# A change to a kernel

A Trainium2 kernel in raw Bass. Each change is traced through the code before it is run; then its result is given, and at the end why.

## The inputs

The reference program's inputs, by name, type and shape:

~~~text
L0_attn_x: float32 [8, 2048, 512]
L0_attn_A: float32 [64, 64]
L0_attn_dt_A: float32 []
L0_attn_B_w: float32 [64, 512]
L0_attn_B_b: float32 [64]
L0_attn_C_w: float32 [64, 512]
L0_attn_C_b: float32 [64]
L0_attn_D_w: float32 [512, 64]
L0_attn_D_b: float32 [512]
L0_attn_conv_w: float32 [512, 1, 3]
L0_attn_conv_b: float32 [512]
L0_attn_gate_w: float32 [1024, 512]
L0_attn_gate_b: float32 [1024]
L0_attn_ln_in_g: float32 [512]
L0_attn_ln_in_b: float32 [512]
L0_attn_ln_st_g: float32 [64]
L0_attn_ln_st_b: float32 [64]
L0_ffn_W: float32 [512, 512]
L0_ffn_b: float32 [512]
L0_ffn_V_r: float32 [512, 32]
L0_ffn_C: float32 [512, 32]
~~~

## The kernel

This version passes the check below. Parts that the changes do not touch are left out, as marked.

~~~python
from contextlib import ExitStack
import numpy as np
import concourse.bass as bass
from concourse import mybir
ALU = mybir.AluOpType
ACT = mybir.ActivationFunctionType
F32 = mybir.dt.float32
I32 = mybir.dt.int32
AX_X = mybir.AxisListType.X
P = 128
B = 8
T = 2048
H = 512
S = 64
R = 32
KH = H // P
CT = 64
NC = T // CT
TOK = B * CT
NJ = TOK // P
BJ = B // NJ
EPS = 1e-5
SQUARINGS = 20
TERMS = 12
OUT = ["out_even", "out_odd"]
VEC = ["ln_g", "ln_b", "conv_w0", "conv_w1", "conv_w2", "conv_b", "gate_b", "in_gate_b", "ffn_b", "D_b"]
SMALL = {"A": (0, S), "AT": (S, S), "st_g": (2 * S, 1), "st_b": (2 * S + 1, 1), "C_b": (2 * S + 2, 1),
# ... lines 28 to 37 stand in the diff
            return ctx.enter_context(nc.sbuf_tensor(name, shape, dt))
        def sem(name):
            return ctx.enter_context(nc.semaphore(name))
        ident = sb("ident", [P, P])
        gateT = sb("gateT", [P, KH, 2 * H])
        WT = sb("WT", [P, KH, H])
        VT = sb("VT", [R, H])
        CrT = sb("CrT", [R, H])
        BT = sb("BT", [P, KH, S])
        CwT = sb("CwT", [P, KH, S])
        DT = sb("DT", [S, H])
        vec = sb("vec", [P, len(VEC), KH])
        small = sb("small", [S, SMALL_W])
# ... lines 51 to 57 stand in the diff
        XX = sb("XX", [S, 2, S])
        mask = sb("mask", [S, SQUARINGS])
        pick = sb("pick", [S, SQUARINGS])
        AC = sb("AC", [S, S])
        M = sb("M", [S, S])
        M2 = sb("M2", [32, 2, S])
        st_b_wide = sb("st_b_wide", [S, P])
        xa = sb("xa", [P, NJ, H])
        xc = sb("xc", [P, NJ, H])
        stats = sb("stats", [P, NJ, 6])
        mv = sb("mv", [P, NJ, 2])
        ln = sb("ln", [P, 8, NJ])
        z = sb("z", [P, NJ, H])
        y = sb("y", [P, KH, B, CT + 2])
        halo = sb("halo", [P, KH, B, 2, NC])
        xnT = sb("xnT", [P, KH, TOK])
        xnorm = [sb(f"xnorm{p}", [P, KH, TOK]) for p in range(2)]
        xg = sb("xg", [P, KH, TOK])
# ... lines 76 to 81 stand in the diff
        wsq = sb("wsq", [P, NJ, S])
        ssq = sb("ssq", [P, 3, NJ])
        wr = sb("wr", [P, NJ, S])
        ys = sb("ys", [S, TOK])
        sgT = sb("sgT", [P, KH, TOK])
# ... lines 87 to 91 left out
        banks = [ctx.enter_context(nc.psum_tensor(f"bank{n}", [P, TOK], F32)) for n in range(8)]
        scanP = banks[0]
        tbank = {}
        for n, (what, k, _) in enumerate(T_USERS):
            tbank[what, k] = banks[1 + n % 2]
        mbank = {}
# ... lines 98 to 107 stand in the diff
        vcol = {n: i for i, n in enumerate(VEC)}
        def v_(name, k):
            return vec[:, vcol[name], k:k + 1]
        def sm(name):
            a, w = SMALL[name]
            return small[:, a:a + w]
        def released(user, i):
            what, k = user
            return {
                "z": lambda: ("y_done", KH, i + 2, k + 1),
                "x": lambda: ("xnT_done", KH, i + 1, k + 1),
                "wr": lambda: ("ys_done", 1, i, 0),
                "o": lambda: ("o_done", NJ, i - 1, k + 1),
                "ffn": lambda: ("silu_done", KH, i, k + 1),
# ... lines 122 to 128 stand in the diff
            if middle:
                return "AFC"
            return {-2: "z", -1: "A", 0: "AF", NC - 1: "FC", NC: "C"}.get(i, "AFC" if 0 < i < NC else "")
        def wait_for(eng, name, per, n, k):
            v = n * per + k
            if isinstance(v, int) and v <= 0:
                return
            eng.wait_ge(s[name], v)
        def hold(eng):
            eng.sem_inc(s["held"], 1)
# ... lines 139 to 154 left out
        def _(sp):
            def load_x(dst, c, name):
# ... lines 157 to 178 stand in the diff
                for b in range(B):
                    sp.dma_start(dw[p][b:b + 1, :, :],
                                 dtok[CT * (b % BJ):CT * (b % BJ) + CT, b // BJ, :]).then_inc(s["d_in"], 16)
            def send_w(c, p):
                wait_for(sp, "w_ready", CT, c, CT)
# ... lines 184 to 192 left out
            def send_out(c, j):
                wait_for(sp, "o_done", NJ, c, j + 1)
                hold(sp)
                for b in range(BJ):
                    sp.dma_start(out[BJ * j + b, bass.ds(c * CT, CT), :],
                                 o[CT * b:CT * b + CT, j % 2, :]).then_inc(s[OUT[j % 2]], 16)
# ... lines 199 to 206 stand in the diff
                if "C" in parts:
                    send_w(i - 1, 1 - p)
                if "A" in parts and (middle or i + 2 < NC):
                    prefetch_xa(i + 2)
                if "C" in parts:
# ... lines 212 to 217 stand in the diff
                if "A" in parts:
                    send_d(i + 1, 1 - p)
# ... lines 220 to 228 left out
            for name in OUT:
                sp.wait_ge(s[name], 8 * B * NC)
# ... lines 231 to 237 stand in the diff
                nc.gpsimd.tensor_tensor(r[:], q[:], minus_half[0:B, 0:1], ALU.pow).then_inc(s["r_ready"], 1)
            def ln_op(n, k):
                mean, var = mv[:, :, 0], mv[:, :, 1]
                nm, a, r1, v2, r2, rr, bx, bz = (ln[:, a, :] for a in range(8))
                if k == 0:
                    wait_for(pool, "mv_done", NJ, n, NJ)
# ... lines 244 to 260 stand in the diff
                ][k]()
                ins.then_inc(s["ln_done"], 1)
            def state_scale(c, k):
                if k == 0:
                    wait_for(pool, "ssq_done", NJ, c, NJ)
                    hold(pool)
# ... lines 267 to 287 stand in the diff
                i = pool.snap(2 * pair)
                iteration(i, "AFC")
                iteration(i + 1, "AFC")
            iteration(NC - 2, "AFC")
            iteration(NC - 1, "FC")
            iteration(NC, "C")
# ... lines 294 to 308 stand in the diff
                wait_for(act, "zfill", KH, c + 1, k + 1)
                wait_for(act, "xnorm_done", KH, c - 1, k + 1)
                a_(y[:, k, :, 1:CT + 1], tbank["z", k][:].rearrange("p (b t) -> p b t", b=B),
                   ACT.Identity, bias=v_("ln_b", k), scale=v_("ln_g", k)).then_inc(s["y_done"], 1)
            def copy_halo(c):
                wait_for(act, "xnorm_done", KH, c, 0)
                nc.scalar.copy(y[:, :, :, 0:CT + 2:CT + 1],
                               halo[:, :, :, :, bass.ds(c, 1)].rearrange("p k b s o -> p k b (s o)")
                               ).then_inc(s["halo_y"], 1)
            def centre_tap(c, k):
                wait_for(act, "y_done", KH, c + 1, k + 1)
                wait_for(act, "xnorm_done", KH, c, k - 1)
                a_(cbank[k % 2][:].rearrange("p (b t) -> p b t", b=B), y[:, k, :, 1:CT + 1],
                   ACT.Identity, bias=v_("conv_b", k), scale=v_("conv_w1", k)).then_inc(s["t1_done"], 1)
            def copy_xnT(c, k):
                wait_for(act, "xfill", KH, c, k + 1)
                wait_for(act, "ffn_mm", KH, c, 0)
                nc.scalar.copy(xnT[:, k, :], tbank["x", k][:]).then_inc(s["xnT_done"], 1)
            def input_gate(c, m):
                wait_for(act, "ig_mm", KH, c, m + 1)
                a_(mbank["ig", m][:], mbank["ig", m][:], ACT.Sigmoid,
                   bias=v_("in_gate_b", m)).then_inc(s["igs_done"], 1)
            def copy_c(c, p):
# ... lines 332 to 337 stand in the diff
                a_(sigf[:, m % 2, :], mbank["ffn", m][:], ACT.Sigmoid,
                   bias=v_("ffn_b", m)).then_inc(s["sigf_done"], 1)
            def gate_sigmoid(c, m):
                wait_for(act, "gate_mm", KH, c, m + 1)
                a_(mbank["gate", m][:], mbank["gate", m][:], ACT.Sigmoid,
# ... lines 343 to 354 stand in the diff
                       scale=ssq[:, 2, j:j + 1]).then_inc(s["wr_done"], 1)
            def state_affine(c):
# ... lines 357 to 384 stand in the diff
                if C:
                    state_squares(i - 1)
# ... lines 387 to 394 left out
                    state_affine(i - 1)
                if F:
# ... lines 397 to 429 stand in the diff
            with act.Fori(1, NC // 2 - 1) as pair:
                i = act.snap(2 * pair)
# ... lines 432 to 437 left out
        def _(dve):
            done = [0]
            def link(ins):
                done[0] += 1
# ... lines 442 to 461 stand in the diff
                    wait_for(dve, "xa_in", 16 * B, n, 0)
# ... lines 463 to 475 stand in the diff
            link(V.tensor_reduce(absrow[0:1, 1:2], banks[7][0:1, 0:S], AX_X, ALU.max))
            dve.wait_ge(s["pe_setup"], 2)
            link(V.tensor_copy(absrow[:, 2:3], banks[7][0:S, 0:1]))
            link(V.tensor_scalar(mask[:], sm("pow"), absrow[:, 2:3], None, ALU.is_lt))
# ... lines 480 to 482 left out
            link(V.tensor_scalar(absrow[:, 4:5], absrow[:, 3:4], 1.0, None, ALU.min))
            link(V.tensor_scalar(As[:].rearrange("p a b -> p (a b)"), As[:].rearrange("p a b -> p (a b)"),
# ... lines 485 to 497 stand in the diff
                                       banks[7][0:S, 0:2 * S]))
            link(V.tensor_reduce(absrow[:, 5:6], XX[:, 0, :], AX_X, ALU.add))
            link(V.tensor_scalar(absrow[:, 6:7], absrow[:, 5:6], -1.0 / S, None, ALU.mult))
            link(V.tensor_scalar(AC[:], XX[:, 0, :], absrow[:, 6:7], None, ALU.add))
            link(V.tensor_scalar(M[:], AC[:], sm("st_g"), None, ALU.mult))
            link(V.tensor_scalar(st_b_wide[:], st_b_wide[:], sm("st_b"), None, ALU.mult))
# ... lines 504 to 525 stand in the diff
                    wait_for(dve, "halo_y", 1, c, 1)
                bank = cbank[k % 2][:].rearrange("p (b t) -> p b t", b=B)
                V.scalar_tensor_tensor(out=bank, in0=y[:, k, :, 0:CT], scalar=v_("conv_w0", k), in1=bank,
                                       op0=ALU.mult, op1=ALU.add).then_inc(s["conv_half"], 1)
            def right_tap(c, k, p):
                wait_for(dve, "conv_half", KH, c, k + 1)
                bank = cbank[k % 2][:].rearrange("p (b t) -> p b t", b=B)
                V.scalar_tensor_tensor(out=xnorm[p][:, k, :].rearrange("p (b t) -> p b t", b=B),
                                       in0=y[:, k, :, 2:CT + 2], scalar=v_("conv_w2", k), in1=bank,
                                       op0=ALU.mult, op1=ALU.add).then_inc(s["xnorm_done"], 1)
            def gated_x(c, m, p):
                wait_for(dve, "igs_done", KH, c, m + 1)
                if m == 0:
                    wait_for(dve, "b_mm", 1, c, 0)
# ... lines 540 to 551 stand in the diff
                                       in1=sigf[:, m % 2, :], op0=ALU.add, op1=ALU.mult
                                       ).then_inc(s["silu_done"], 1)
            def whole_gate(c, m, p):
                wait_for(dve, "gates_done", KH, c, m + 1)
                wait_for(dve, "silu_done", KH, c, m + 1)
                V.tensor_tensor(G[p][:, m, :], mbank["gate", m][:], G[p][:, m, :],
                                ALU.mult).then_inc(s["g_done"], 1)
# ... lines 559 to 562 left out
                V.tensor_tensor(ys[:], tbank["wr", 0][0:S, :], cT[p][:], ALU.mult).then_inc(s["ys_done"], 1)
# ... lines 564 to 568 left out
                V.scalar_tensor_tensor(out=sgT[:, m, :], in0=mbank["ssm", m][:], scalar=v_("D_b", m),
                                       in1=G[p][:, m, :], op0=ALU.add, op1=ALU.mult
                                       ).then_inc(s["sg_done"], 1)
            def add_x(c, j):
                wait_for(dve, "ofill", NJ, c, j + 1)
                wait_for(dve, OUT[j % 2], 8 * B, c, 16 * BJ * (j // 2))
                if j == 0:
                    wait_for(dve, "xc_in", 16 * B, c, 16 * B)
                V.tensor_tensor(o[:, j % 2, :], tbank["o", j][:], xc[:, j, :],
                                ALU.add).then_inc(s["o_done"], 1)
            def step(i, p, t):
# ... lines 580 to 584 left out
                V.scalar_tensor_tensor(out=w, in0=scanP[0:B, 0:S], scalar=r[:], in1=w,
                                       op0=ALU.mult, op1=ALU.add).then_inc(s["w_ready"], 1)
                wait_for(dve, "w_ready", CT, i, t + 1)
# ... lines 588 to 629 stand in the diff
                i = dve.snap(2 * pair)
# ... lines 631 to 636 left out
        def _(pe):
            mm = nc.tensor.matmul
            tp = nc.tensor.transpose
            def fill_z(c, k, i, middle):
                wait_for(pe, "z_done", NJ, c + 1, NJ)
                wait_bank(pe, T_USERS, "z", k, i, middle)
                for j in range(NJ):
                    ins = tp(tbank["z", k][:, P * j:P * j + P], z[:, j, P * k:P * k + P], ident[:])
                ins.then_inc(s["zfill"], 1)
            def fill_x(c, k, i, middle):
                wait_for(pe, "xn_done", NJ, c, NJ)
                wait_bank(pe, T_USERS, "x", k, i, middle)
# ... lines 649 to 667 stand in the diff
                    wait_bank(pe, M_USERS, "ffn", m, i, middle)
                ins = mm(mbank["ffn", m][:], WT[:, k, P * m:P * m + P], xnT[:, k, :],
# ... lines 670 to 672 left out
            def gate(c, m, k, p, i, middle):
# ... lines 674 to 679 left out
            def in_gate(c, m, k, p, i, middle):
                if k == 0:
                    wait_for(pe, "xnorm_done", KH, c, KH)
                    wait_bank(pe, M_USERS, "ig", m, i, middle)
                ins = mm(mbank["ig", m][:], gateT[:, k, H + P * m:H + P * m + P], xnorm[p][:, k, :],
# ... lines 685 to 699 stand in the diff
                    wait_bank(pe, M_USERS, "c", 0, i, middle)
                ins = mm(mbank["c", 0][0:S, :], CwT[:, k, :], xnorm[p][:, k, :],
                         start=(k == 0), stop=(k == KH - 1))
                if k == KH - 1:
                    ins.then_inc(s["c_mm"], 1)
            def ssm(c, m, i, middle):
                if m == 0:
                    wait_for(pe, "ys_done", 1, c, 1)
                wait_bank(pe, M_USERS, "ssm", m, i, middle)
                mm(mbank["ssm", m][:], DT[:, P * m:P * m + P], ys[:],
                   start=True, stop=True).then_inc(s["ssm_mm"], 1)
            def step(i, t):
                wait_for(pe, "wT_ready", CT, i, t + 1)
                hold(pe)
# ... lines 714 to 722 stand in the diff
            mm(banks[7][0:S, 0:1], ones[0:1, 0:S], absrow[0:1, 1:2], start=True, stop=True
               ).then_inc(s["pe_setup"], 1)
            for n in range(TERMS):
                pe.wait_ge(s["dve_setup"], SETUP_SERIES + n)
                mm(banks[7][0:S, 0:S], As[:, 1, :], XX[:, 0, :], start=True, stop=True
# ... lines 728 to 759 stand in the diff
                A, F, C = ("A" in parts), ("F" in parts), ("C" in parts)
# ... lines 761 to 790 stand in the diff
                i = pe.snap(2 * pair)
                iteration(i, 0, "AFC", True)
                iteration(i + 1, 1, "AFC", True)
# ... lines 794 to 803 stand in the diff
    from concourse.bass_utils import run_bass_kernel_spmd as _run
# ... lines 805 to 808 left out
    parts = {"ln_g": at["ln_in_g"], "ln_b": at["ln_in_b"], "conv_w0": conv[:, 0], "conv_w1": conv[:, 1],
             "conv_w2": conv[:, 2], "conv_b": at["conv_b"], "gate_b": at["gate_b"][:H],
             "in_gate_b": at["gate_b"][H:], "ffn_b": a["L0_ffn_b"], "D_b": at["D_b"]}
    vec = np.stack([blocks(parts[n]) for n in VEC], axis=1)
    powers = np.float32(2.0) ** np.arange(SQUARINGS, dtype=np.float32)
    halves = np.float32(0.5) ** np.arange(1, SQUARINGS + 1, dtype=np.float32)
    small = np.concatenate([
        at["A"], at["A"].T, at["ln_st_g"][:, None], at["ln_st_b"][:, None], at["C_b"][:, None],
        np.broadcast_to(at["dt_A"].reshape(1, 1), (S, 1)),
        np.broadcast_to(powers, (S, SQUARINGS)), np.broadcast_to(halves, (S, SQUARINGS))], axis=1)
# ... lines 819 to 824 left out
    held, args = {}, []
    for name, v in arrays.items():
        v = np.ascontiguousarray(v)
        held[f"in_{name}"] = v
        args.append(nc.dram_tensor(f"in_{name}", v.shape, mybir.dt.from_np(v.dtype), kind="ExternalInput").ap())
# ... lines 830 to 833 left out
~~~

## The check

Each version is built for the chip and then run in the instruction-level simulator with its race detector on. The run must end, and the outputs must be finite and agree with the reference within bounds. A version can fail by a data race, a semaphore race, a deadlock, NaN or inf, wrong values, a read of memory that it has not written, or a refusal by the build. The simulator fills memory that was never written with NaN and refuses most reads of bytes that still belong to an earlier tile.

## Change 1, to the kernel above

~~~diff
--- before.py
+++ after.py
@@ -28,10 +28,32 @@
          "dt": (2 * S + 3, 1), "pow": (2 * S + 4, SQUARINGS), "inv": (2 * S + 4 + SQUARINGS, SQUARINGS)}
 SMALL_W = 2 * S + 4 + 2 * SQUARINGS
 T_USERS = [("wr", 0, "C")] + [("z", k, "A") for k in range(KH)] + [("x", k, "A") for k in range(KH)] \
-    + [("o", j, "C") for j in range(NJ)]
-M_USERS = [("ffn", m, "F") for m in range(KH)] + [("gate", 0, "F")] + [("ssm", m, "C") for m in range(KH)] \
-    + [("gate", m, "F") for m in range(1, KH)] + [("ig", m, "A") for m in range(KH)] \
-    + [("b", 0, "A"), ("c", 0, "A")]
+    + [("o", j, "C") for j in range(NJ)] + [("d", 0, "A")]
+M_USERS = [("ffn", m, "F") for m in range(KH)] + [("ssm", m, "C") for m in range(KH)] \
+    + [("gate", m, "F") for m in range(3)] + [("ig", m, "A") for m in range(KH)] \
+    + [("b", 0, "A"), ("gate", 3, "F"), ("c", 0, "A")]
+PE_FFN = range(0, 16)
+PE_W = range(10, 14)
+PE_SSM = range(16, 20)
+PE_Z = (20, 20, 22, 22)
+PE_X = (27, 27, 29, 29)
+PE_GATE = (21, 23, 24, 25) + (26, 28, 30, 31) + (32, 33, 34, 35) + (56, 57, 58, 59)
+PE_O = range(30, 46)
+PE_IG = range(36, 52)
+PE_B = range(52, 56)
+PE_D = 57
+PE_C = range(60, 64)
+V_STATS = range(0, 4)
+V_AGGR = 4
+V_SILU = (5, 9, 13, 17)
+V_YS = 15
+V_SG = range(18, 22)
+V_CONV = range(23, 31)
+V_G = (31, 33, 37, 61)
+V_ADD = (35, 39, 43, 47)
+V_XG = (41, 45, 49, 53)
+POOL_RS = (5, 6, 7)
+POOL_LN = (8, 8, 9, 10, 11, 12, 13, 14, 15, 16, 16, 17)
 def build(nc, x, ident_d, gateT_d, WT_d, VT_d, CrT_d, BT_d, CwT_d, DT_d, vec_d, small_d, Bb_d, out):
     with ExitStack() as ctx:
         def sb(name, shape, dt=F32):
@@ -51,7 +73,7 @@
         Bb = sb("Bb", [1, S])
         ones = sb("ones", [1, P])
         minus_half = sb("minus_half", [P, NJ])
-        dbias = sb("dbias", [P, S])
+        dbias = sb("dbias", [S, 1])
         btmp = sb("btmp", [P, KH])
         As = sb("As", [S, 2, S])
         absrow = sb("absrow", [S, 8])
@@ -76,6 +98,7 @@
         sigf = sb("sigf", [P, 2, TOK])
         G = [sb(f"G{p}", [P, KH, TOK]) for p in range(2)]
         cT = [sb(f"cT{p}", [S, TOK]) for p in range(2)]
+        dT = sb("dT", [S, TOK])
         dtok = sb("dtok", [P, NJ, S])
         dw = [sb(f"dw{p}", [32, CT, S]) for p in range(2)]
         wtok = sb("wtok", [P, NJ, S])
@@ -98,10 +121,11 @@
         for n, (what, k, _) in enumerate(M_USERS):
             mbank[what, k] = banks[[3, 4, 7][n % 3]]
         cbank = [banks[5], banks[6]]
-        names = """held consts weights_in halo_in xa_in xc_in d_in w_in out_even out_odd dve_cleared pool_cleared pe_setup dve_setup m2_in wprime_mm wprime_done
+        wbank = [banks[3], banks[4], banks[7], banks[3]]
+        names = """held consts weights_in halo_in xa_in xc_in d_in w_in out_even out_odd dve_cleared pool_cleared pe_setup dve_setup halo_zeroed xc_cleared m2_in wprime_mm wprime_done
             p_ready r_ready w_ready q_ready wT_ready
             stats_done mv_done ln_done z_done zfill y_done halo_y t1_done conv_half xnorm_done xn_done xfill xnT_done
-            ig_mm igs_done xg_done b_mm dtok_done c_mm cT_done
+            ig_mm igs_done xg_done b_mm dT_done dfill dtok_done c_mm cT_done
             ffn_mm sigf_done silu_done gate_mm gates_done g_done
             ssq_done rs_done wr_done wrfill sn_done ys_done ssm_mm sg_done ofill o_done""".split()
         s = {n: sem(n) for n in names}
@@ -122,7 +146,8 @@
                 "gate": lambda: ("g_done", KH, i, k + 1),
                 "ssm": lambda: ("sg_done", KH, i - 1, k + 1),
                 "ig": lambda: ("xg_done", KH, i + 1, k + 1),
-                "b": lambda: ("dtok_done", 1, i + 1, 1),
+                "b": lambda: ("dT_done", 1, i + 1, 1),
+                "d": lambda: ("dtok_done", 1, i + 1, 1),
                 "c": lambda: ("cT_done", 1, i + 1, 1),
             }[what]()
         def parts_of(i, middle):
@@ -157,22 +182,26 @@
                 for b in range(B):
                     sp.dma_start(dst[CT * (b % BJ):CT * (b % BJ) + CT, b // BJ, :],
                                  x[b, bass.ds(c * CT, CT), :]).then_inc(s[name], 16)
-            for dst, src in [(small[:], small_d), (ident[:], ident_d), (vec[:], vec_d), (Bb[:], Bb_d),
-                             (VT[:], VT_d), (CrT[:], CrT_d),
-                             (WT[:], WT_d.rearrange("(k p) n -> p k n", p=P))]:
+            for dst, src in [(small[:], small_d), (ident[:], ident_d), (vec[:], vec_d), (Bb[:], Bb_d)]:
                 sp.dma_start(dst, src).then_inc(s["consts"], 16)
-            sp.wait_ge(s["dve_cleared"], 1)
+            load_x(xa, 0, "xa_in")
+            sp.wait_ge(s["xc_cleared"], 1)
             for b in range(B):
                 p0 = CT * (b % BJ)
-                sp.dma_start(xa[p0 + 1:p0 + NC, b // BJ, :],
-                             x[b, CT - 1:T - 1:CT, :]).then_inc(s["halo_in"], 16)
-                sp.dma_start(xa[p0 + NC:p0 + 2 * NC - 1, b // BJ, :],
-                             x[b, CT:T:CT, :]).then_inc(s["halo_in"], 16)
-            for dst, src in [(BT[:], BT_d.rearrange("(k p) n -> p k n", p=P)),
+                for a, e in ((1, NC // 2 + 1), (NC // 2 + 1, NC)):
+                    sp.dma_start(xc[p0 + a:p0 + e, b // BJ, :],
+                                 x[b, CT * a - 1:CT * (e - 1):CT, :]).then_inc(s["halo_in"], 16)
+                for a, e in ((0, NC // 2), (NC // 2, NC - 1)):
+                    sp.dma_start(xc[p0 + NC + a:p0 + NC + e, b // BJ, :],
+                                 x[b, CT * (a + 1):CT * e + 1:CT, :]).then_inc(s["halo_in"], 16)
+            for dst, src in [(BT[:], BT_d.rearrange("(k p) n -> p k n", p=P)), (VT[:], VT_d), (CrT[:], CrT_d),
+                             (WT[:], WT_d.rearrange("(k p) n -> p k n", p=P)),
                              (gateT[:], gateT_d.rearrange("(k p) n -> p k n", p=P)),
                              (CwT[:], CwT_d.rearrange("(k p) n -> p k n", p=P)), (DT[:], DT_d)]:
                 sp.dma_start(dst, src).then_inc(s["weights_in"], 16)
             def send_d(c, p):
+                if isinstance(c, int) and c == 0:
+                    sp.wait_ge(s["pool_cleared"], 2)
                 wait_for(sp, "dtok_done", 1, c, 1)
                 hold(sp)
                 wait_for(sp, "w_in", 16 * B, c - 1, 0)
@@ -199,8 +228,6 @@
             sp.wait_ge(s["dve_setup"], SETUP_M - 7)
             for h in range(2):
                 sp.dma_start(M2[:, h, :], M[32 * h:32 * h + 32, :]).then_inc(s["m2_in"], 16)
-            sp.wait_ge(s["z_done"], NJ)
-            load_x(xa, 0, "xa_in")
             prefetch_xa(1)
             send_d(0, 0)
             def iteration(i, p, parts, middle):
@@ -212,6 +239,8 @@
                     for j in range(NJ):
                         send_out(i - 1, j)
                 if "F" in parts:
+                    wait_for(sp, "z_done", NJ, i, NJ)
+                    hold(sp)
                     wait_for(sp, "o_done", NJ, i, 0)
                     hold(sp)
                     load_x(xc, i, "xc_in")
@@ -231,7 +260,9 @@
         @block.gpsimd
         def _(pool):
             nc.gpsimd.memset(minus_half[:], -0.5).then_inc(s["pool_cleared"], 1)
-            pool.wait_ge(s["pool_cleared"], 1)
+            nc.gpsimd.memset(dw[0][:], 0.0)
+            nc.gpsimd.memset(dw[1][:], 0.0).then_inc(s["pool_cleared"], 1)
+            pool.wait_ge(s["pool_cleared"], 2)
             pool.wait_ge(s["dve_cleared"], 1)
             def step(i, t):
                 wait_for(pool, "q_ready", CT, i, t + 1)
@@ -244,17 +275,19 @@
                     wait_for(pool, "xn_done", NJ, n - 1, 0)
                     wait_for(pool, "z_done", NJ, n, 0)
                 else:
-                    wait_for(pool, "ln_done", 10, n, k)
+                    wait_for(pool, "ln_done", LN_OPS, n, k)
                 hold(pool)
                 g = nc.gpsimd
                 ins = [
                     lambda: g.tensor_scalar(nm, mean, -1.0, None, ALU.mult),
                     lambda: g.tensor_scalar(a, var, EPS, None, ALU.add),
-                    lambda: g.tensor_tensor(r1, a, minus_half[:], ALU.pow),
+                    lambda: g.tensor_tensor(r1[:, 0:2], a[:, 0:2], minus_half[:, 0:2], ALU.pow),
+                    lambda: g.tensor_tensor(r1[:, 2:4], a[:, 2:4], minus_half[:, 2:4], ALU.pow),
                     lambda: g.tensor_tensor(v2, var, r1, ALU.mult),
                     lambda: g.tensor_tensor(v2, v2, r1, ALU.mult),
                     lambda: g.tensor_scalar(a, v2, EPS, None, ALU.add),
-                    lambda: g.tensor_tensor(r2, a, minus_half[:], ALU.pow),
+                    lambda: g.tensor_tensor(r2[:, 0:2], a[:, 0:2], minus_half[:, 0:2], ALU.pow),
+                    lambda: g.tensor_tensor(r2[:, 2:4], a[:, 2:4], minus_half[:, 2:4], ALU.pow),
                     lambda: g.tensor_tensor(rr, r1, r2, ALU.mult),
                     lambda: g.tensor_tensor(bx, nm, r1, ALU.mult),
                     lambda: g.tensor_tensor(bz, nm, rr, ALU.mult),
@@ -267,21 +300,24 @@
                     nc.gpsimd.tensor_scalar(ssq[:, 1, :], ssq[:, 0, :], EPS, None,
                                             ALU.add).then_inc(s["rs_done"], 1)
                 else:
-                    wait_for(pool, "rs_done", 2, c, 1)
+                    wait_for(pool, "rs_done", 3, c, k)
                     wait_for(pool, "wr_done", NJ, c, 0)
-                    nc.gpsimd.tensor_tensor(ssq[:, 2, :], ssq[:, 1, :], minus_half[:],
+                    half = slice(2 * k - 2, 2 * k)
+                    nc.gpsimd.tensor_tensor(ssq[:, 2, half], ssq[:, 1, half], minus_half[:, half],
                                             ALU.pow).then_inc(s["rs_done"], 1)
             for n in range(2):
-                for k in range(10):
+                for k in range(LN_OPS):
                     ln_op(n, k)
             def iteration(i, parts):
                 for t in range(CT):
                     if "F" in parts:
                         step(i, t)
-                    if "C" in parts and t in (6, 7):
-                        state_scale(i - 1, t - 6)
-                    if "A" in parts and 8 <= t < 18:
-                        ln_op(i + 2, t - 8)
+                    if "C" in parts and t in POOL_RS:
+                        state_scale(i - 1, POOL_RS.index(t))
+                    if "A" in parts:
+                        for k in range(LN_OPS):
+                            if POOL_LN[k] == t:
+                                ln_op(i + 2, k)
             iteration(0, "AF")
             iteration(1, "AFC")
             with pool.Fori(1, NC // 2 - 1) as pair:
@@ -294,15 +330,16 @@
         @block.scalar
         def _(act):
             a_ = nc.scalar.activation
-            def normalise_z(n):
-                wait_for(act, "ln_done", 10, n, 10)
+            def normalise_z(n, src=xa):
+                wait_for(act, "ln_done", LN_OPS, n, LN_OPS)
                 wait_for(act, "xfill", KH, n - 1, 0)
                 for j in range(NJ):
-                    a_(z[:, j, :], xa[:, j, :], ACT.Identity, bias=ln[:, 7, j:j + 1],
+                    a_(z[:, j, :], src[:, j, :], ACT.Identity, bias=ln[:, 7, j:j + 1],
                        scale=ln[:, 5, j:j + 1]).then_inc(s["z_done"], 1)
-            def normalise_x(c):
-                wait_for(act, "zfill", KH, c + 1, KH)
-                for j in range(NJ):
+            def normalise_x(c, tiles):
+                if tiles[0] == 0:
+                    wait_for(act, "zfill", KH, c + 1, KH)
+                for j in tiles:
                     a_(z[:, j, :], xa[:, j, :], ACT.Identity, bias=ln[:, 6, j:j + 1],
                        scale=ln[:, 2, j:j + 1]).then_inc(s["xn_done"], 1)
             def make_y(c, k):
@@ -332,6 +369,14 @@
                 wait_for(act, "c_mm", 1, c, 1)
                 wait_for(act, "ys_done", 1, c - 1, 0)
                 a_(cT[p][:], mbank["c", 0][0:S, :], ACT.Identity, bias=sm("C_b")).then_inc(s["cT_done"], 1)
+            def copy_dT(c):
+                wait_for(act, "b_mm", 1, c, 1)
+                a_(dT[:], mbank["b", 0][0:S, :], ACT.Identity, bias=dbias[:]).then_inc(s["dT_done"], 1)
+            def copy_dtok(c):
+                wait_for(act, "dfill", 1, c, 1)
+                wait_for(act, "d_in", 16 * B, c, 0)
+                nc.scalar.copy(dtok[:].rearrange("p j e -> p (j e)"),
+                               tbank["d", 0][:, 0:NJ * S]).then_inc(s["dtok_done"], 1)
             def ffn_sigmoid(c, m):
                 wait_for(act, "ffn_mm", KH, c, m + 1)
                 wait_for(act, "silu_done", KH, c, m - 1)
@@ -343,12 +388,12 @@
                    bias=v_("gate_b", m)).then_inc(s["gates_done"], 1)
             def state_squares(c):
                 wait_for(act, "w_in", 16 * B, c, 16 * B)
-                wait_for(act, "rs_done", 2, c, 0)
+                wait_for(act, "rs_done", 3, c, 0)
                 for j in range(NJ):
                     a_(wsq[:, j, :], wtok[:, j, :], ACT.Square, scale=float(S) ** -0.5,
                        accum_out=ssq[:, 0, j:j + 1]).then_inc(s["ssq_done"], 1)
             def state_normalise(c):
-                wait_for(act, "rs_done", 2, c, 2)
+                wait_for(act, "rs_done", 3, c, 3)
                 wait_for(act, "wrfill", 1, c, 0)
                 for j in range(NJ):
                     a_(wr[:, j, :], wtok[:, j, :], ACT.Copy,
@@ -357,28 +402,37 @@
                 wait_for(act, "wrfill", 1, c, 1)
                 bank = tbank["wr", 0][0:S, :]
                 a_(bank, bank, ACT.Identity, bias=sm("st_b"), scale=sm("st_g")).then_inc(s["sn_done"], 1)
-            act.wait_ge(s["consts"], 16 * 7)
+            act.wait_ge(s["consts"], 16 * 4)
             act.wait_ge(s["dve_setup"], SETUP_VEC)
-            normalise_z(0)
+            normalise_z(0, xc)
             for k in range(KH):
                 act.wait_ge(s["zfill"], k + 1)
                 a_(halo[:, k].rearrange("p b s c -> p (b s c)"), tbank["z", k][:], ACT.Identity,
                    bias=v_("ln_b", k), scale=v_("ln_g", k)).then_inc(s["y_done"], 1)
             normalise_z(1)
-            act.wait_ge(s["dve_setup"], SETUP_HALO)
+            def part_a(c):
+                for k in range(2):
+                    make_y(c, k)
+                for k in range(2):
+                    centre_tap(c, k)
+                for k in range(2, 4):
+                    make_y(c, k)
+                normalise_x(c, (0, 1))
+                centre_tap(c, 2)
+                normalise_x(c, (2, 3))
+            def part_b(c):
+                centre_tap(c, 3)
+                for k in range(KH):
+                    copy_xnT(c, k)
+            act.wait_ge(s["halo_zeroed"], 1)
             copy_halo(0)
-            for k in range(2):
-                make_y(0, k)
-                centre_tap(0, k)
-            make_y(0, 2)
-            make_y(0, 3)
-            normalise_x(0)
-            centre_tap(0, 2)
-            centre_tap(0, 3)
-            for k in range(KH):
-                copy_xnT(0, k)
+            part_a(0)
+            part_b(0)
             for m in range(KH):
                 input_gate(0, m)
+            act.wait_ge(s["dve_setup"], SETUP_M + 1)
+            copy_dT(0)
+            copy_dtok(0)
             copy_c(0, 0)
             def iteration(i, p, parts):
                 A, F, C = ("A" in parts), ("F" in parts), ("C" in parts)
@@ -397,33 +451,23 @@
                     ffn_sigmoid(i, 3)
                 if A:
                     normalise_z(i + 2)
+                    copy_halo(i + 1)
+                    part_a(i + 1)
                 if F:
                     gate_sigmoid(i, 0)
                 if A:
-                    copy_halo(i + 1)
-                    for k in range(2):
-                        make_y(i + 1, k)
-                        centre_tap(i + 1, k)
-                    make_y(i + 1, 2)
-                    make_y(i + 1, 3)
-                    normalise_x(i + 1)
-                    centre_tap(i + 1, 2)
+                    part_b(i + 1)
                 if F:
                     gate_sigmoid(i, 1)
-                if A:
-                    copy_xnT(i + 1, 0)
-                    centre_tap(i + 1, 3)
-                    copy_xnT(i + 1, 1)
-                if F:
                     gate_sigmoid(i, 2)
                 if A:
-                    copy_xnT(i + 1, 2)
-                    copy_xnT(i + 1, 3)
+                    for m in range(KH):
+                        input_gate(i + 1, m)
+                    copy_dT(i + 1)
+                    copy_dtok(i + 1)
                 if F:
                     gate_sigmoid(i, 3)
                 if A:
-                    for m in range(KH):
-                        input_gate(i + 1, m)
                     copy_c(i + 1, 1 - p)
             iteration(0, 0, "AF")
             iteration(1, 1, "AFC")
@@ -442,20 +486,16 @@
                 ins.then_inc(s["dve_setup"], 1)
                 dve.wait_ge(s["dve_setup"], done[0])
             V = nc.vector
-            V.memset(xa[:], 0.0)
+            V.memset(xc[:], 0.0).then_inc(s["xc_cleared"], 1)
             V.memset(ones[:], 1.0)
-            V.memset(dw[0][:], 0.0)
-            V.memset(dw[1][:], 0.0)
             V.memset(wT[:], 0.0)
             V.memset(st_b_wide[:], 1.0)
             V.memset(r[:], -1.0).then_inc(s["dve_cleared"], 1)
-            dve.wait_ge(s["consts"], 16 * 7)
+            dve.wait_ge(s["consts"], 16 * 4)
             dve.wait_ge(s["dve_cleared"], 1)
-            def row_stats(n):
-                if n == 0:
-                    dve.wait_ge(s["halo_in"], 16 * 2 * B)
+            def row_stats(n, src):
                 for j in range(NJ):
-                    bn_stats(n, j)
+                    V.bn_stats(stats[:, j, :], src[:, j, :]).then_inc(s["stats_done"], 1)
                 aggregate(n)
             def bn_stats(n, j):
                 if j == 0:
@@ -463,13 +503,12 @@
                 V.bn_stats(stats[:, j, :], xa[:, j, :]).then_inc(s["stats_done"], 1)
             def aggregate(n):
                 wait_for(dve, "stats_done", NJ, n, NJ)
-                wait_for(dve, "ln_done", 10, n, 0)
+                wait_for(dve, "ln_done", LN_OPS, n, 0)
                 hold(dve)
                 for j in range(NJ):
                     V.bn_aggr(mv[:, j, :], stats[:, j, :]).then_inc(s["mv_done"], 1)
             link(V.tensor_scalar(vec[:, vcol["conv_w1"], :], vec[:, vcol["conv_w1"], :], 1.0, None, ALU.add))
             assert done[0] == SETUP_VEC
-            row_stats(0)
             link(V.tensor_scalar(As[:].rearrange("p a b -> p (a b)"), small[:, 0:2 * S], sm("dt"), None, ALU.mult))
             link(V.tensor_reduce(absrow[:, 0:1], As[:, 0, :], AX_X, ALU.add, apply_absolute_value=True))
             dve.wait_ge(s["pe_setup"], 1)
@@ -485,13 +524,23 @@
                                  absrow[:, 4:5], None, ALU.mult))
             link(V.tensor_copy(XX[:, 0, :], ident[0:S, 0:S]))
             assert done[0] == SETUP_SERIES
+            dve.wait_ge(s["halo_in"], 16 * 4 * B)
+            row_stats(0, xc)
             for n in range(TERMS, 0, -1):
                 dve.wait_ge(s["pe_setup"], 3 + TERMS - n)
                 link(V.scalar_tensor_tensor(out=XX[:, 0, :], in0=banks[7][0:S, 0:S], scalar=1.0 / n,
                                             in1=ident[0:S, 0:S], op0=ALU.mult, op1=ALU.add))
+            dve.wait_ge(s["xa_in"], 16 * B)
+            row_stats(1, xa)
             dve.wait_ge(s["pe_setup"], 3 + TERMS)
             link(V.tensor_copy(XX[:, 1, :], banks[7][0:S, 0:S]))
             for n in range(SQUARINGS):
+                if n == SQUARINGS - 7:
+                    dve.wait_ge(s["y_done"], KH)
+                    for k in range(KH):
+                        V.memset(halo[:, k, :, 0, 0], 0.0)
+                        ins = V.memset(halo[:, k, :, 1, NC - 1], 0.0)
+                    ins.then_inc(s["halo_zeroed"], 1)
                 dve.wait_ge(s["pe_setup"], 4 + TERMS + n)
                 link(V.copy_predicated(XX[:].rearrange("p a b -> p (a b)"),
                                        mask[:, n:n + 1].bitcast(I32).to_broadcast([S, 2 * S]),
@@ -504,22 +553,16 @@
             link(V.tensor_reduce(absrow[0:1, 7:8], Bb[:], AX_X, ALU.add))
             link(V.tensor_scalar(absrow[0:1, 7:8], absrow[0:1, 7:8], -1.0 / S, None, ALU.mult))
             link(V.tensor_scalar(Bb[:], Bb[:], absrow[0:1, 7:8], None, ALU.add))
-            dve.wait_ge(s["weights_in"], 16 * 4)
+            dve.wait_ge(s["weights_in"], 16 * 7)
             link(V.tensor_reduce(btmp[:], BT[:], AX_X, ALU.add))
             link(V.tensor_scalar(btmp[:], btmp[:], -1.0 / S, None, ALU.mult))
             link(V.tensor_tensor(BT[:], BT[:], btmp[:].unsqueeze(2).to_broadcast([P, KH, S]), ALU.add))
             assert done[0] == SETUP_M
             dve.wait_ge(s["pe_setup"], SQ_END + 1)
-            link(V.tensor_copy(dbias[:], banks[7][:, 0:S]))
+            link(V.tensor_copy(dbias[:], banks[7][0:S, 0:1]))
             for k in range(KH):
                 dve.wait_ge(s["wprime_mm"], k + 1)
-                V.tensor_tensor(WT[:, k, :], WT[:, k, :], banks[7][:], ALU.add).then_inc(s["wprime_done"], 1)
-            dve.wait_ge(s["y_done"], KH)
-            for k in range(KH):
-                V.memset(halo[:, k, :, 0, 0], 0.0)
-                ins = V.memset(halo[:, k, :, 1, NC - 1], 0.0)
-            link(ins)
-            assert done[0] == SETUP_HALO
+                V.tensor_tensor(WT[:, k, :], WT[:, k, :], wbank[k][:], ALU.add).then_inc(s["wprime_done"], 1)
             def left_tap(c, k):
                 wait_for(dve, "t1_done", KH, c, k + 1)
                 if k == 0:
@@ -540,12 +583,6 @@
                     wait_for(dve, "xnorm_done", KH, c, KH)
                 V.tensor_tensor(xg[:, m, :], mbank["ig", m][:], xnorm[p][:, m, :],
                                 ALU.mult).then_inc(s["xg_done"], 1)
-            def scan_input(c):
-                wait_for(dve, "b_mm", 1, c, 1)
-                wait_for(dve, "d_in", 16 * B, c, 0)
-                V.tensor_tensor(dtok[:], mbank["b", 0][:, 0:NJ * S].rearrange("p (j e) -> p j e", j=NJ),
-                                dbias[:].unsqueeze(1).to_broadcast([P, NJ, S]),
-                                ALU.add).then_inc(s["dtok_done"], 1)
             def silu(c, m, p):
                 wait_for(dve, "sigf_done", KH, c, m + 1)
                 V.scalar_tensor_tensor(out=G[p][:, m, :], in0=mbank["ffn", m][:], scalar=v_("ffn_b", m),
@@ -588,42 +625,41 @@
                 V.tensor_tensor_reduce(wq[:], w, w, 1.0 / S, EPS, ALU.mult, ALU.add,
                                        q[:]).then_inc(s["q_ready"], 1)
                 V.transpose(wT[:], dw[p][:, t, :]).then_inc(s["wT_ready"], 1)
-            row_stats(1)
             for k in range(KH):
                 left_tap(0, k)
                 right_tap(0, k, 0)
             for m in range(KH):
                 gated_x(0, m, 0)
-            scan_input(0)
             def iteration(i, p, parts):
                 A, F, C = ("A" in parts), ("F" in parts), ("C" in parts)
                 for t in range(CT):
                     if F:
                         step(i, p, t)
                     if A:
-                        if t < NJ:
+                        if t in V_STATS:
                             bn_stats(i + 2, t)
-                        if t == NJ:
+                        if t == V_AGGR:
                             aggregate(i + 2)
-                        if 26 <= t < 34:
-                            (left_tap(i + 1, (t - 26) // 2) if t % 2 == 0
-                             else right_tap(i + 1, (t - 26) // 2, 1 - p))
-                        if t in (41, 45, 49, 53):
-                            gated_x(i + 1, (t - 41) // 4, 1 - p)
-                        if t == 57:
-                            scan_input(i + 1)
+                        if t in V_CONV:
+                            k, second = divmod(V_CONV.index(t), 2)
+                            if second:
+                                right_tap(i + 1, k, 1 - p)
+                            else:
+                                left_tap(i + 1, k)
+                        if t in V_XG:
+                            gated_x(i + 1, V_XG.index(t), 1 - p)
                     if F:
-                        if t in (6, 10, 14, 18):
-                            silu(i, (t - 6) // 4, p)
-                        if t in (21, 34, 35, 38):
-                            whole_gate(i, (21, 34, 35, 38).index(t), p)
+                        if t in V_SILU:
+                            silu(i, V_SILU.index(t), p)
+                        if t in V_G:
+                            whole_gate(i, V_G.index(t), p)
                     if C:
-                        if t == 16:
+                        if t == V_YS:
                             state_times_c(i - 1, 1 - p)
-                        if 22 <= t < 26:
-                            gated_ssm(i - 1, t - 22, 1 - p)
-                        if t in (36, 37, 39, 40):
-                            add_x(i - 1, (36, 37, 39, 40).index(t))
+                        if t in V_SG:
+                            gated_ssm(i - 1, V_SG.index(t), 1 - p)
+                        if t in V_ADD:
+                            add_x(i - 1, V_ADD.index(t))
             iteration(0, 0, "AF")
             iteration(1, 1, "AFC")
             with dve.Fori(1, NC // 2 - 1) as pair:
@@ -649,19 +685,28 @@
                 for j in range(NJ):
                     ins = tp(tbank["x", k][:, P * j:P * j + P], z[:, j, P * k:P * k + P], ident[:])
                 ins.then_inc(s["xfill"], 1)
-            def fill_w(c, i, middle):
-                wait_for(pe, "wr_done", NJ, c, NJ)
-                wait_bank(pe, T_USERS, "wr", 0, i, middle)
+            def fill_w(c, j, i, middle):
+                if j == 0:
+                    wait_for(pe, "wr_done", NJ, c, NJ)
+                    wait_bank(pe, T_USERS, "wr", 0, i, middle)
+                    hold(pe)
+                ins = tp(tbank["wr", 0][0:S, P * j:P * j + P], wr[:, j, :], ident[:])
+                if j == NJ - 1:
+                    ins.then_inc(s["wrfill"], 1)
+            def fill_o(c, j, m, i, middle):
+                if m == 0:
+                    wait_for(pe, "sg_done", KH, c, KH)
+                    wait_bank(pe, T_USERS, "o", j, i, middle)
+                ins = tp(tbank["o", j][:, P * m:P * m + P], sgT[:, m, P * j:P * j + P], ident[:])
+                if m == KH - 1:
+                    ins.then_inc(s["ofill"], 1)
+            def fill_d(c, i, middle):
+                wait_for(pe, "dT_done", 1, c, 1)
+                wait_bank(pe, T_USERS, "d", 0, i, middle)
                 hold(pe)
                 for j in range(NJ):
-                    ins = tp(tbank["wr", 0][0:S, P * j:P * j + P], wr[:, j, :], ident[:])
-                ins.then_inc(s["wrfill"], 1)
-            def fill_o(c, j, i, middle):
-                wait_for(pe, "sg_done", KH, c, KH)
-                wait_bank(pe, T_USERS, "o", j, i, middle)
-                for m in range(KH):
-                    ins = tp(tbank["o", j][:, P * m:P * m + P], sgT[:, m, P * j:P * j + P], ident[:])
-                ins.then_inc(s["ofill"], 1)
+                    ins = tp(tbank["d", 0][:, S * j:S * j + S], dT[:, P * j:P * j + P], ident[0:S, 0:S])
+                ins.then_inc(s["dfill"], 1)
             def ffn(c, m, k, i, middle):
                 if k == 0:
                     wait_for(pe, "xnT_done", KH, c, KH)
@@ -685,15 +730,12 @@
                          start=(k == 0), stop=(k == KH - 1))
                 if k == KH - 1:
                     ins.then_inc(s["ig_mm"], 1)
-            def b_half(c, half, i, middle):
-                if half == 0:
-                    wait_for(pe, "xg_done", KH, c, KH)
+            def b_proj(c, k, i, middle):
+                if k == 0:
                     wait_bank(pe, M_USERS, "b", 0, i, middle)
-                for j in range(2 * half, 2 * half + 2):
-                    for k in range(KH):
-                        ins = mm(mbank["b", 0][:, S * j:S * j + S], xg[:, k, P * j:P * j + P], BT[:, k, :],
-                                 start=(k == 0), stop=(k == KH - 1))
-                if half:
+                wait_for(pe, "xg_done", KH, c, k + 1)
+                ins = mm(mbank["b", 0][0:S, :], BT[:, k, :], xg[:, k, :], start=(k == 0), stop=(k == KH - 1))
+                if k == KH - 1:
                     ins.then_inc(s["b_mm"], 1)
             def c_proj(c, k, p, i, middle):
                 if k == 0:
@@ -714,9 +756,7 @@
                 mm(scanP[0:B, 0:S], wT[:, 0:B], M2[:, 0, :], start=True, stop=False)
                 mm(scanP[0:B, 0:S], wT[:, 32:32 + B], M2[:, 1, :], start=False, stop=True
                    ).then_inc(s["p_ready"], 1)
-            pe.wait_ge(s["consts"], 16 * 7)
-            for k in range(KH):
-                fill_z(-1, k, -2, False)
+            pe.wait_ge(s["consts"], 16 * 4)
             pe.wait_ge(s["dve_setup"], SETUP_VEC + 2)
             tp(banks[7][0:1, 0:S], absrow[:, 0:1], ident[0:S, 0:S]).then_inc(s["pe_setup"], 1)
             pe.wait_ge(s["dve_setup"], SETUP_VEC + 3)
@@ -728,32 +768,36 @@
                    ).then_inc(s["pe_setup"], 1)
             pe.wait_ge(s["dve_setup"], SETUP_SERIES + TERMS)
             tp(banks[7][0:S, 0:S], XX[:, 0, :], ident[0:S, 0:S]).then_inc(s["pe_setup"], 1)
+            for k in range(KH):
+                fill_z(-1, k, -2, False)
             for n in range(SQUARINGS):
+                if n == SQUARINGS - 6:
+                    for k in range(KH):
+                        fill_z(0, k, -1, False)
                 pe.wait_ge(s["dve_setup"], SETUP_SERIES + TERMS + 1 + n)
                 mm(banks[7][0:S, 0:S], XX[:, 1, :], XX[:, 0, :], start=True, stop=True)
                 mm(banks[7][0:S, S:2 * S], XX[:, 0, :], XX[:, 1, :], start=True, stop=True
                    ).then_inc(s["pe_setup"], 1)
             pe.wait_ge(s["dve_setup"], SETUP_M)
-            mm(banks[7][:, 0:S], st_b_wide[:], AC[:], start=True, stop=False)
-            mm(banks[7][:, 0:S], ones[:], Bb[:], start=False, stop=True).then_inc(s["pe_setup"], 1)
+            mm(banks[7][0:S, 0:1], AC[:], sm("st_b"), start=True, stop=False)
+            mm(banks[7][0:S, 0:1], Bb[:], ones[0:1, 0:1], start=False, stop=True).then_inc(s["pe_setup"], 1)
             mm(scanP[0:B, 0:S], st_b_wide[:, 0:B], AC[:], start=True, stop=True).then_inc(s["p_ready"], 1)
             pe.wait_ge(s["dve_setup"], SETUP_M + 1)
             for k in range(KH):
-                if k:
-                    pe.wait_ge(s["wprime_done"], k)
-                mm(banks[7][:], VT[:, P * k:P * k + P], CrT[:], start=True, stop=True
+                if k == KH - 1:
+                    pe.wait_ge(s["wprime_done"], 1)
+                mm(wbank[k][:], VT[:, P * k:P * k + P], CrT[:], start=True, stop=True
                    ).then_inc(s["wprime_mm"], 1)
-            pe.wait_ge(s["wprime_done"], KH)
             pe.wait_ge(s["m2_in"], 32)
             for k in range(KH):
-                fill_z(0, k, -1, False)
-            for k in range(KH):
                 fill_x(0, k, -1, False)
+            pe.wait_ge(s["wprime_done"], KH)
             for m in range(KH):
                 for k in range(KH):
                     in_gate(0, m, k, 0, -1, False)
-            b_half(0, 0, -1, False)
-            b_half(0, 1, -1, False)
+            for k in range(KH):
+                b_proj(0, k, -1, False)
+            fill_d(0, -1, False)
             for k in range(KH):
                 c_proj(0, k, 0, -1, False)
             def iteration(i, p, parts, middle):
@@ -761,30 +805,33 @@
                 for t in range(CT):
                     if F:
                         step(i, t)
-                        if t < 16:
-                            ffn(i, t // KH, t % KH, i, middle)
-                        if 16 <= t < 20:
-                            gate(i, 0, t - 16, p, i, middle)
-                        if 24 <= t < 36:
-                            gate(i, 1 + (t - 24) // KH, t % KH, p, i, middle)
+                        if t in PE_FFN:
+                            ffn(i, *divmod(PE_FFN.index(t), KH), i, middle)
                     if C:
-                        if t == 12:
-                            fill_w(i - 1, i, middle)
-                        if 20 <= t < 24:
-                            ssm(i - 1, t - 20, i, middle)
-                        if t in (34, 35, 37, 38):
-                            fill_o(i - 1, (34, 35, 37, 38).index(t), i, middle)
+                        if t in PE_W:
+                            fill_w(i - 1, PE_W.index(t), i, middle)
+                        if t in PE_SSM:
+                            ssm(i - 1, PE_SSM.index(t), i, middle)
                     if A:
-                        if 22 <= t < 26:
-                            fill_z(i + 1, t - 22, i, middle)
-                        if 29 <= t < 33:
-                            fill_x(i + 1, t - 29, i, middle)
-                        if 36 <= t < 52:
-                            in_gate(i + 1, (t - 36) // KH, t % KH, 1 - p, i, middle)
-                        if t in (54, 55):
-                            b_half(i + 1, t - 54, i, middle)
-                        if 56 <= t < 60:
-                            c_proj(i + 1, t - 56, 1 - p, i, middle)
+                        for k in range(KH):
+                            if PE_Z[k] == t:
+                                fill_z(i + 1, k, i, middle)
+                            if PE_X[k] == t:
+                                fill_x(i + 1, k, i, middle)
+                    if F and t in PE_GATE:
+                        m, k = divmod(PE_GATE.index(t), KH)
+                        gate(i, m, k, p, i, middle)
+                    if C and t in PE_O:
+                        fill_o(i - 1, *divmod(PE_O.index(t), KH), i, middle)
+                    if A:
+                        if t in PE_IG:
+                            in_gate(i + 1, *divmod(PE_IG.index(t), KH), 1 - p, i, middle)
+                        if t in PE_B:
+                            b_proj(i + 1, PE_B.index(t), i, middle)
+                        if t == PE_D:
+                            fill_d(i + 1, i, middle)
+                        if t in PE_C:
+                            c_proj(i + 1, PE_C.index(t), 1 - p, i, middle)
             iteration(0, 0, "AF", False)
             iteration(1, 1, "AFC", False)
             with pe.Fori(1, NC // 2 - 1) as pair:
@@ -794,10 +841,10 @@
             iteration(NC - 2, 0, "AFC", False)
             iteration(NC - 1, 1, "FC", False)
             iteration(NC, 0, "C", False)
+LN_OPS = 12
 SETUP_VEC = 1
 SETUP_SERIES = SETUP_VEC + 11
 SETUP_M = SETUP_SERIES + TERMS + 1 + SQUARINGS + 11
-SETUP_HALO = SETUP_M + 2
 SQ_END = 3 + TERMS + SQUARINGS
 def kernel(**inputs):
     import concourse.bacc as _bacc
~~~

### Trace

1. Inventory, in diff order.
 - Tables: `T_USERS` gains `("d",0,"A")`; `M_USERS` is reordered; slot tables are added.
 - `dbias` becomes [S,1]; `dT` [S,TOK] is new. `wbank` is banks 3, 4, 7, 3. Semaphores `halo_zeroed`, `xc_cleared`, `dT_done`, `dfill` are new.
 - SP: halo rows go into `xc` through 32 DMAs, `xa` loads at once, three weights move from `consts` to `weights_in`, and the `xc` load waits on `z_done`.
 - Pool: clears `dw`; 12 layer-norm ops; state scaling in three ops.
 - ACT: `part_a`, `part_b`, `copy_dT`, `copy_dtok`. DVE: setup reordered, `scan_input` removed, slots moved.
 - PE: `b_proj`, `fill_d`, split `fill_w` and `fill_o`, setup reordered.

2. Halo in `xc`. For the left side, (1,17) reads `x[b, 63:1024:64]`, which is 16 rows for 16 partitions; (17,32) reads 1087..1983, 15 rows. For the right side, (0,16) reads 64..1024, 16 rows, and (16,31) reads 1088..1984, 15 rows. That is 4 DMAs per b, matching `16 * 4 * B`. The two unfilled partitions per b hold the `xc` memset, which SP awaits through `xc_cleared`. Can `load_x(xc, 0)` overwrite rows still in use? It waits `z_done` 4, reached by `normalise_z(0, xc)`, itself behind `ln_done` 12, `mv_done` 4 and the `bn_stats` reads. Closed.

3. Constants. `consts` now counts small, ident, vec and Bb: 64. `weights_in` counts BT, VT, CrT, WT, gateT, CwT and DT: 112, as DVE waits. PE reads VT and CrT after `SETUP_M + 1`, which follows that DVE wait.

4. Setup order, searched for a cycle. DVE runs `row_stats(0, xc)` before the TERMS loop, so PE can finish the series and then `fill_z(-1)`, which needs `z_done` 4. ACT evacuates with `y_done` 1..4. `row_stats(1, xa)` precedes the squarings and waits `ln_done` 12, which Pool supplies without DVE. At n=13 DVE waits `y_done` 4 and raises `halo_zeroed`; at n=14 PE runs `fill_z(0)`, whose z2 and z3 need `make_y(0,0)` and `make_y(0,1)`. ACT reaches them after `copy_halo(0)`, which needs only `halo_zeroed`. Then `centre_tap(0,2)` waits for `right_tap(0,0)`, behind DVE's whole setup; PE needs nothing from ACT until `fill_x(0)`, which follows the four W' products. No cycle.
 Overwriting z in `normalise_z(1)` is safe because ACT has already waited `zfill` 4.

5. Link counts. `row_stats` and the halo memsets use no `link`, so `SETUP_SERIES` and `SETUP_M` keep their values; only the former halo link after `SETUP_M + 1` vanished with `SETUP_HALO`.

6. W' banks. k=0,1,2 use banks 3, 4, 7 and k=3 uses bank 3 after `wprime_done` 1. Bank 7 still held the dbias product; PE waits `SETUP_M + 1`, the link of the copy. `in_gate(0)` waits `wprime_done` 4.

7. `dbias`: `AC` as lhsT with `st_b` gives [S,1], plus `Bb` transposed times one. It is the old row turned into a column, and `dT` has state on partitions, so a per-partition bias fits. `b_proj` gives [64,512]; `fill_d` transposes [64,128] blocks into [128,64] at column 64j, the layout of `dtok`. ACT waits `SETUP_M + 1` before reading `dbias`. `copy_dT(c)` overwrites `dT` after ACT already waited `dfill` for c-1. `copy_dtok` waits `d_in` 128c, so the earlier DMA has finished.

8. `dw` clearing on Pool. The increment to 2 sits on the second memset; each Q7 core finishes its share of one before the next, and the Trainium skill's GPSIMD page says completion needs all eight cores. `send_d(0,0)` waits 2, and DVE's data arrives through that DMA.

9. T banks: wr→1, z→2,1,2,1, x→2,1,2,1, o→2,1,2,1, d→2. PE slots in a middle trip: wr 10–13, z 20/22, x 27/29, o 30–45, d 57, the same order as the table. o2 at 38 needs `add_x(0)`, slot 35; o3 at 42 needs slot 39; d at 57 needs slot 43; z0 next trip needs `dtok_done`.

10. M banks: ffn 3,4,7,3; ssm 4,7,3,4; gate0–2 7,3,4; ig 7,3,4,7; b 3; gate3 4; c 7. 18 users keep the rotation closed. ssm0 at 16 needs silu(1), slot 9; ssm2 at 18 needs silu(3), slot 17; ssm3 at 19 needs sg(0), slot 18. ig0 at 36 needs G(0), slot 31; ig2 at 44 needs slot 37; gate3 at 56 needs xg(2), slot 49. ffn1 next trip needs G(3), slot 61. `wait_bank`'s body is left out, but it works from this table.

11. DVE slots against ACT order. DVE at t may wait on PE work up to t. left_tap(0) at 23 needs z fills at 20; left_tap(2) at 27 needs centre_tap(2), behind z fills at 22 and right_tap(0) at 24; left_tap(3) at 29 needs `gate_sigmoid(0)`, PE slot 25. G(1) at 33 sits behind `part_b`, needing x fills at 29 and gate1 at 31. G(3) at 61 sits behind `copy_dtok` (57) and gate3 (59). YS at 15 needs wr at 13. Part of ACT's early order is left out; silu(0) at 5 needs only `ffn_sigmoid(0)`, PE slot 3, and Pool's scales end at 7, before wr at 10.

12. Does late gate3 leave `xnorm[p]` open to the next trip's right_tap? DVE's G(3) waited `gates_done`, hence `gate_mm`, before writing it. Closed.

13. Pool counts. Twelve lambdas, twelve entries in `POOL_LN`, every wait uses `LN_OPS`. State scaling: waits 3c+1 and 3c+2 with halves 0:2 and 2:4; consumers wait 3c and 3c+3. Consistent.

14. Final trips. In "FC" gate3 follows gate2 in bank 4, G(2) at 37. In "C" only wr, ssm and o run, in order. Growth in SBUF is about 2 KiB.

15. Weighing: no fault found. The riskiest new access is DVE's bank 7 dbias read beside PE's W' write, closed by `pe.wait_ge(s["dve_setup"], SETUP_M + 1)`. The forecast is a pass, with the left-out `wait_bank` and ACT lines the remaining doubt.

Verdict before the run: it passes the check (chance of passing: 86 in 100).

### Result

The version passed the check.

## Why change 1 passed

A near version deadlocked:

~~~text
DeadlockException: Deadlock detected!
simulate(): machine quiescent with 25 timeline(s) still parked — deadlock:
  core 0 I-108: parked on SemWait { wait: SyncWait { sync_type: semaphore, id: 134, ant_name: Some("xn_done"), wait_mode: sem_ge_imm, wait_value: Some(4), wait_reg: None }, receive_overhead_ns: 0 }
  core 0 I-2163: parked on SemWait { wait: SyncWait { sync_type: semaphore, id: 133, ant_name: Some("xnorm_done"), wait_mode: sem_ge_imm, wait_value: Some(1), wait_reg: None }, receive_overhead_ns: 8 }
[cut]
~~~

From that version to this one:

~~~diff
--- before.py
+++ after.py
@@ -425,8 +425,8 @@
                 for k in range(KH):
                     copy_xnT(c, k)
+            act.wait_ge(s["halo_zeroed"], 1)
+            copy_halo(0)
             part_a(0)
             part_b(0)
-            act.wait_ge(s["halo_zeroed"], 1)
-            copy_halo(0)
             for m in range(KH):
                 input_gate(0, m)
@@ -536,4 +536,10 @@
             link(V.tensor_copy(XX[:, 1, :], banks[7][0:S, 0:S]))
             for n in range(SQUARINGS):
+                if n == SQUARINGS - 7:
+                    dve.wait_ge(s["y_done"], KH)
+                    for k in range(KH):
+                        V.memset(halo[:, k, :, 0, 0], 0.0)
+                        ins = V.memset(halo[:, k, :, 1, NC - 1], 0.0)
+                    ins.then_inc(s["halo_zeroed"], 1)
                 dve.wait_ge(s["pe_setup"], 4 + TERMS + n)
                 link(V.copy_predicated(XX[:].rearrange("p a b -> p (a b)"),
@@ -558,9 +564,4 @@
                 dve.wait_ge(s["wprime_mm"], k + 1)
                 V.tensor_tensor(WT[:, k, :], WT[:, k, :], wbank[k][:], ALU.add).then_inc(s["wprime_done"], 1)
-            dve.wait_ge(s["y_done"], KH)
-            for k in range(KH):
-                V.memset(halo[:, k, :, 0, 0], 0.0)
-                ins = V.memset(halo[:, k, :, 1, NC - 1], 0.0)
-            ins.then_inc(s["halo_zeroed"], 1)
             def left_tap(c, k):
                 wait_for(dve, "t1_done", KH, c, k + 1)
~~~

The easiest place to break was the order on ACT before the first chunk. DVE's `left_tap(0, 0)` runs `wait_for(dve, "halo_y", 1, c, 1)`, so it needs `halo_y` at 1, and only `copy_halo(0)` raises that. `centre_tap(0, 2)`, inside `part_a(0)`, waits `xnorm_done` at 1, which `right_tap(0, 0)` raises after `left_tap(0, 0)`.

The near version issued `part_a(0)` before `copy_halo(0)`. On ACT's in-order queue that closes a ring: ACT waits for DVE's tap, and DVE waits for a copy behind ACT's own wait. The message shows `xnorm_done` parked at 1, the count that `centre_tap(0, 2)` is the first on ACT to wait for, and `xn_done` parked at 4, a count that `fill_x` on PE waits for (the message names no engine, and the body of SP's `prefetch_xa` is not printed); it is out of reach, since `normalise_x(0, (2, 3))` stands behind the same tap.

In the passing version `copy_halo(0)` comes first. It needs `halo_zeroed`, so DVE's memsets moved into the squarings at `n == SQUARINGS - 7`. Had they stayed after the `wprime_done` loop, PE's `fill_z(0)` at `n == SQUARINGS - 6` would need `y_done` from an ACT held at `halo_zeroed`, while DVE could not leave the squarings without PE (not run; `wait_bank`'s body is not printed). The deciding rule, in-order issue against waits, comes from the code, and the PSUM page calls ScalarE and VectorE queues strict FIFO.

On a chip. No chip run of this version is shown, and a pass in the simulator leaves that open.

The trace in hindsight. The forecast was right. Step 4 decided it: it placed the memsets at n=13, `fill_z(0)` at n=14, and `copy_halo(0)` before the wait of `centre_tap(0,2)` on `right_tap(0,0)`. It did not name the `halo_y` wait in `left_tap`, the other half of the ring that the near version closed, so its "No cycle" was reached without that edge. The recounted numbers hold: 16 and 15 halo rows, waits of 64 and 112, and the bank and slot lists of steps 9 to 11. Steps 10 and 11 leaned on the left-out `wait_bank` and part of ACT's order; the pass settles those doubts for the simulator only.

To carry over. When setup work is reordered on an in-order engine, follow each wait on another engine back to its increment, and check that no increment it depends on is issued later on the waiting engine, here `halo_y` behind `centre_tap`.
